# A change to a kernel

A Trainium2 kernel in raw Bass. Each change is traced through the code before it is run; then its result is given, and at the end why.

## The inputs

From the reference program:

~~~python
kernel_name = 'mk_xattn_seq_d1_seqx_r2_879c67'
_drawn_inputs = setup_inputs
def setup_inputs(seed: int=0):
    np.random.seed(seed)
    _w = jnp.asarray
    def _rec_inputs():
        import jax
        import jax.numpy as jnp
        _rk = jax.random.key(seed)
        x = 7.22e-05 + 1 * jax.random.normal(jax.random.fold_in(_rk, 1), (32, 256, 1024), jnp.float32)
        _lenS = 256 - jax.random.randint(jax.random.fold_in(_rk, 7), (32,), 0, max(1, 256 // 4) + 1, jnp.int32)
        _lenS2 = 256 - jax.random.randint(jax.random.fold_in(_rk, 8), (32,), 0, max(1, 256 // 4) + 1, jnp.int32)
        _ctx_2048P = jax.random.normal(jax.random.fold_in(_rk, 11), (32, 16, 1024), jnp.float32)
        _ctx_2048c = jax.random.dirichlet(jax.random.fold_in(_rk, 511), 0.3 * jnp.ones((16,), jnp.float32), (32, 256))
        _ctx_2048t = jnp.einsum('bsk,bkd->bsd', _ctx_2048c, _ctx_2048P)
        _ctx_2048t = _ctx_2048t * jax.lax.rsqrt(jnp.mean(jnp.square(_ctx_2048t)) + 1e-12) * 0.953939
        ctx_2048 = 4.13588e-05 + 0.999923 * (_ctx_2048t + 0.3 * jax.random.normal(jax.random.fold_in(_rk, 611), (32, 256, 1024), jnp.float32))
        return (x, ctx_2048)
    x, ctx_2048 = _rec_inputs()
    def _L0_xattn_setup():
        import jax, jax.numpy as jnp
        import numpy as np
        B, C, N = (8, 256, 1024)
        key = jax.random.key(seed)
        ks = jax.random.split(key, 7)
        s = 1.0 / np.sqrt(C)
        return {'x': jax.random.normal(ks[0], (B, C, N), dtype=jnp.float32), 'y': jax.random.normal(ks[1], (B, C, N), dtype=jnp.float32), 'w_qk': jax.random.normal(ks[2], (C, C), dtype=jnp.float32) * s, 'w_v': jax.random.normal(ks[3], (C, C), dtype=jnp.float32) * s, 'b_v': jax.random.normal(ks[4], (C,), dtype=jnp.float32) * s, 'w_t': jax.random.normal(ks[5], (C, C), dtype=jnp.float32) * s, 'b_t': jax.random.normal(ks[6], (C,), dtype=jnp.float32) * s}
    _L0_xattn_all = _L0_xattn_setup()
    _L0_xattn_in = {k: v for k, v in _L0_xattn_all.items() if k in ('w_qk', 'w_v', 'b_v', 'w_t', 'b_t')}
    del _L0_xattn_all
    return {'x': x, 'ctx_2048': ctx_2048, 'L0_xattn_w_qk': _L0_xattn_in['w_qk'], 'L0_xattn_w_v': _L0_xattn_in['w_v'], 'L0_xattn_b_v': _L0_xattn_in['b_v'], 'L0_xattn_w_t': _L0_xattn_in['w_t'], 'L0_xattn_b_t': _L0_xattn_in['b_t']}
def setup_inputs(seed=0):
    import zlib
    import numpy as np
    out = dict(_drawn_inputs(seed))
    spreads = {}
    factors = {}
    for name, (base, spread) in spreads.items():
        noise = np.random.default_rng([zlib.crc32(name.encode()), seed]).standard_normal(out[name].shape)
        drawn = base * np.exp(spread * noise) if base else spread * noise
        out[name] = jnp.asarray(drawn.astype(out[name].dtype))
    for name, factor in factors.items():
        out[name] = (out[name] * factor).astype(out[name].dtype)
    return out
~~~

## The kernel

This version passes the check below. Parts that the changes do not touch are left out, as marked.

~~~python
import concourse.bass as bass
from concourse import mybir
from concourse.alu_op_type import AluOpType as ALU
from contextlib import ExitStack
FP32 = mybir.dt.float32
FP32R = mybir.dt.float32r
ACT = mybir.ActivationFunctionType
AX = mybir.AxisListType
P = 128
Q = 32
BANK = 512
EPS = 1e-07
BIG = 3.0e38
WARM = 4
DMA = 16
Y_A11, Y_A12, Y_A22, Y_S1, Y_S2, Y_S3, Y_S4 = range(7)
B_11, B_N22, B_N21, B_T1, B_T2N, B_T4, B_T3 = range(7)
EV_S1, EV_U2, EV_U3, EV_S5 = range(4)
T_1, T_2N, T_4, T_3 = range(4)
def xattn_kernel(nc: bass.Bass, x: bass.AP, y: bass.AP, w_qk: bass.AP, w_v: bass.AP, b_v: bass.AP,
                 w_t_T: bass.AP, b_t: bass.AP, out: bass.AP):
    B, C, N = x.shape
    KT = C // P
    NT = N // P
    NP = NT // 2
    NH = N // BANK
    def by_channel(ap):
        return ap.rearrange("(k p) n -> p k n", p=P)
# ... lines 29 to 32 left out
    with ctx:
        def sb(name, shape, dt=FP32):
            return ctx.enter_context(nc.sbuf_tensor(name, shape, dt))
        def sem(name):
            return ctx.enter_context(nc.semaphore(name))
        g_hi, g_lo = sb("g_hi", [P, KT, C], FP32R), sb("g_lo", [P, KT, C], FP32R)
        wtT_hi, wtT_lo = sb("wtT_hi", [P, KT, C], FP32R), sb("wtT_lo", [P, KT, C], FP32R)
        x_sb = [sb(f"x_sb{i}", [P, KT, N]) for i in range(2)]
# ... lines 41 to 52 left out
        colsum = sb("colsum", [P, N])
        turn_buf = sb("turn_buf", [P, N])
        res = sb("res", [P, KT, N])
        sb("gap_hnT", [P, 112])
        hnT_hi, hnT_lo = sb("hnT_hi", [P, KT, C], FP32R), sb("hnT_lo", [P, KT, C], FP32R)
        bv_sb, bt_sb = sb("bv_sb", [P, KT]), sb("bt_sb", [P, KT])
        eps_wb, bias, neg_bias = sb("eps_wb", [P, KT]), sb("bias", [P, KT]), sb("neg_bias", [P, KT])
        zeros = sb("zeros", [P, C])
# ... lines 61 to 64 left out
        wv_sb = res[:, 0, KT * C:2 * KT * C].rearrange("p (k c) -> p k c", k=KT)
        wtT_sb = res[:, 1, 0:KT * C].rearrange("p (k c) -> p k c", k=KT)
        pv = ctx.enter_context(nc.psum_tensor("pv", [P, KT, N], FP32))
        row_a = ctx.enter_context(nc.psum_tensor("row_a", [P, N], FP32))
        row_b = ctx.enter_context(nc.psum_tensor("row_b", [P, N], FP32))
        left, right = slice(0, BANK), slice(BANK, N)
        bank_a, bank_e = row_a[:, left], row_a[:, right]
        bank_c, bank_b = row_b[:, left], row_b[:, right]
        wqk_in, weights_in, y_in = sem("wqk_in"), sem("weights_in"), sem("y_in")
        x_in = [sem(f"x_in{kt}") for kt in range(KT)]
        out_stored = [sem(f"out_stored{mt}") for mt in range(KT)]
        zeros_made, eps_made = sem("zeros_made"), sem("eps_made")
        setup_mm, setup_dve = sem("setup_mm"), sem("setup_dve")
        setup_y, g_split = sem("setup_y"), sem("g_split")
        a_hi_done, a_lo_done = sem("a_hi_done"), sem("a_lo_done")
        g_done, z_done = sem("g_done"), sem("z_done")
        b_done, e_done, row_a_done, row_b_done = sem("b_done"), sem("e_done"), sem("row_a_done"), sem("row_b_done")
        pv_done, w_done = sem("pv_done"), sem("w_done")
        x_hi_done, y_hi_done, x_biased = sem("x_hi_done"), sem("y_hi_done"), sem("x_biased")
        neg_b11_made, gx_hi_done, t_hi_done = sem("neg_b11_made"), sem("gx_hi_done"), sem("t_hi_done")
# ... lines 85 to 87 left out
        max_done, inv_done = sem("max_done"), sem("inv_done")
        p_lo_done, z_lo_done, acc_done = sem("p_lo_done"), sem("z_lo_done"), sem("acc_done")
        turned, s_parted, s_gathered = sem("turned"), sem("s_parted"), sem("s_gathered")
        s_summed, s_inverted, s_shared = sem("s_summed"), sem("s_inverted"), sem("s_shared")
        s_spread = sem("s_spread")
        scaled, out_ready = sem("scaled"), sem("out_ready")
        last_scaled, last_low, last_pv = sem("last_scaled"), sem("last_low"), sem("last_pv")
        x_lo_done, y_lo_done = sem("x_lo_done"), sem("y_lo_done")
        summed, t3_made, t_lo_done = sem("summed"), sem("t3_made"), sem("t_lo_done")
        block = ctx.enter_context(nc.Block())
        def run_batches(eng, first, second, middle, last):
            first(0)
            second(1)
            with eng.Fori(0, (B - 4) // 2) as i:
                middle(2 * i + 2, 0)
                middle(2 * i + 3, 1)
            middle(B - 2, 0)
            last(B - 1)
        @block.sync
        def _(sp):
            def load_x(b, par, kt):
                sp.dma_start(x_sb[par][:, kt, :], x_dram[b][:, kt, :]).then_inc(x_in[kt], DMA)
            def load_y(b):
                sp.dma_start(y_raw[:, 0, :], y_dram[b][:, 0, BANK:N]).then_inc(y_in, DMA)
                sp.dma_start(y_raw[:, 2:4, :], y_dram[b][:, 1, :].rearrange("p (h n) -> p h n", h=NH)
                             ).then_inc(y_in, DMA)
                sp.dma_start(y_raw[:, 1, :], y_dram[b][:, 0, 0:BANK]).then_inc(y_in, DMA)
            def store(b, mt):
                sp.wait_ge(out_ready, KT * b + mt + 1)
                sp.dma_start(out_dram[b][:, mt, :], res[:, mt, :]).then_inc(out_stored[mt], DMA)
            def batch(b, par, first=False, last=False):
                if not last:
                    sp.wait_ge(y_hi_done, NP * (b + 1))
                    sp.wait_ge(y_lo_done, NP * (b + 1))
                    load_y(b + 1)
                for t in range(KT):
                    if not first:
                        store(b - 1, t)
                    if not last:
                        load_x(b + 1, 1 - par, t)
            sp.dma_start(wqk_sb, by_channel(w_qk)).then_inc(wqk_in, DMA)
            for kt in range(KT):
                load_x(0, 0, kt)
            load_y(0)
            sp.dma_start(wtT_sb, by_channel(w_t_T)).then_inc(weights_in, DMA)
            sp.dma_start(wv_sb, by_channel(w_v)).then_inc(weights_in, DMA)
            with nc.allow_non_contiguous_dma(reason="256 biases, once"):
                sp.dma_start(bv_sb[:, :], b_v.rearrange("(k p) -> p k", p=P)).then_inc(weights_in, DMA)
                sp.dma_start(bt_sb[:, :], b_t.rearrange("(k p) -> p k", p=P)).then_inc(weights_in, DMA)
            run_batches(sp, lambda b: batch(b, 0, first=True), lambda b: batch(b, 1), batch,
                        lambda b: batch(b, 1, last=True))
            for q in range(KT * NH):
                mt, cols = q // NH, slice(q % NH * BANK, (q % NH + 1) * BANK)
                sp.wait_ge(out_ready, KT * (B - 1) + q + 1)
                sp.dma_start(out_dram[B - 1][:, mt, cols], res[:, mt, cols]).then_inc(out_stored[mt], DMA)
            for mt in range(KT):
                sp.wait_ge(out_stored[mt], DMA * (B - 1 + NH))
        @block.gpsimd
        def _(pool):
            def x_low(b, par, kt):
                pool.wait_ge(x_hi_done, KT * b + kt + 1)
                nc.gpsimd.tensor_tensor(x_lo[par][:, kt, :], x_sb[par][:, kt, :],
                                        x_hi[par][:, kt, :].bitcast(FP32), ALU.subtract).then_inc(x_lo_done, 1)
            def y_sums(b):
                pool.wait_ge(y_in, 3 * DMA * (b + 1))
                nc.gpsimd.tensor_tensor(y_raw[:, 4, :], y_raw[:, 0, :], y_raw[:, 3, :], ALU.add).then_inc(summed, 1)
                nc.gpsimd.tensor_tensor(y_raw[:, 6, :], y_raw[:, 0, :], y_raw[:, 1, :], ALU.add).then_inc(summed, 1)
                pool.wait_ge(summed, 4 * b + 1)
                nc.gpsimd.tensor_tensor(y_raw[:, 5, :], y_raw[:, 4, :], y_raw[:, 1, :], ALU.add).then_inc(summed, 1)
                pool.wait_ge(summed, 4 * b + 3)
                nc.gpsimd.tensor_tensor(y_raw[:, 7, :], y_raw[:, 5, :], y_raw[:, 2, :], ALU.add).then_inc(summed, 1)
            def y_low(b, t, sums=False):
                of, cols = 3 if sums else 0, slice(t * P, (t + 1) * P)
                pool.wait_ge(y_hi_done, NP * b + t + 1)
                nc.gpsimd.tensor_tensor(y_lo[:, of:, cols], y_raw[:, 1 + of:8, cols], y_hi[:, of:, cols].bitcast(FP32),
                                        ALU.subtract).then_inc(y_lo_done, 1)
            def t_three(b):
                pool.wait_ge(t_made, 3 * b + 2)
                nc.gpsimd.tensor_tensor(t_raw[:, T_3, :], neg_b11[:, :], t_raw[:, T_2N, :],
                                        ALU.subtract).then_inc(t3_made, 1)
            def t_low(b, h):
                pool.wait_ge(t_hi_done, 2 * b + h + 1)
                nc.gpsimd.tensor_tensor(gx_lo[:, 3 + 2 * h:5 + 2 * h, :], t_raw[:, 2 * h:2 * h + 2, :],
                                        gx_hi[:, 3 + 2 * h:5 + 2 * h, :].bitcast(FP32),
                                        ALU.subtract).then_inc(t_lo_done, 1)
            def batch(b, par, last=False):
                if not last:
                    y_sums(b + 1)
                    y_low(b + 1, 0)
                    for kt in range(KT):
                        x_low(b + 1, 1 - par, kt)
                    pool.wait_ge(p_lo_done, NT * (b + 1))
                    for t in range(1, NP):
                        y_low(b + 1, t)
                    t_three(b + 1)
                    t_low(b + 1, 0)
                    t_low(b + 1, 1)
            x_low(0, 0, 0)
            pool.wait_ge(a_hi_done, 1)
            pool.wait_ge(setup_y, 3)
            nc.gpsimd.tensor_tensor(y_lo[:, 0:3, 0:P], y_raw[:, 1:4, 0:P], y_hi[:, 0:3, 0:P].bitcast(FP32),
                                    ALU.subtract).then_inc(a_lo_done, 1)
            nc.gpsimd.tensor_tensor(y_raw[:, 7, :], y_raw[:, 5, :], y_raw[:, 2, :], ALU.add).then_inc(summed, 4)
            t_three(0)
            y_low(0, 0, sums=True)
            pool.wait_ge(t_lo_done, 1)
            t_low(0, 1)
            for t in range(1, NP):
                y_low(0, t)
            run_batches(pool, lambda b: batch(b, 0), lambda b: batch(b, 1), batch,
                        lambda b: batch(b, 1, last=True))
            for r in range(2):
                pool.wait_ge(last_scaled, r + 1)
                pool.wait_ge(p_hi_done, NT * B - 1 + r)
                nc.gpsimd.tensor_tensor(p_lo[r][:, :], p_sb[r][:, :], p_hi[r][:, :].bitcast(FP32),
                                        ALU.subtract).then_inc(last_low, 1)
        @block.scalar
        def _(act):
            def x_high(b, par, kt, early=False):
                act.wait_ge(x_in[kt], DMA * (b + 1))
                if not early:
                    act.wait_ge(w_done, KT * (b - 1))
                nc.scalar.activation(x_hi[par][:, kt, :], x_sb[par][:, kt, :], ACT.Copy).then_inc(x_hi_done, 1)
            def x_bias(b, par, kt):
                act.wait_ge(x_lo_done, KT * b + kt + 1)
                nc.scalar.activation(x_sb[par][:, kt, :], x_sb[par][:, kt, :], ACT.Identity,
                                     bias=bias[:, kt:kt + 1]).then_inc(x_biased, 1)
            def y_high(b, t, first=False, sums=False):
                of, cols = 3 if sums else 0, slice(t * P, (t + 1) * P)
                act.wait_ge(summed, 4 * (b + 1))
                if not first:
                    act.wait_ge(row_b_done, NP * (b - 1) + t + 1)
                nc.scalar.activation(y_hi[:, of:, cols], y_raw[:, 1 + of:8, cols], ACT.Copy).then_inc(y_hi_done, 1)
            def gx_high(b, first=False):
                act.wait_ge(g_done, 4 * b + 1)
                if not first:
# ... lines 224 to 232 left out
            def t_high(b, h):
                act.wait_ge(t_made, 3 * b + 2 + h)
                if h:
                    act.wait_ge(t3_made, b + 1)
                nc.scalar.activation(gx_hi[:, 3 + 2 * h:5 + 2 * h, :], t_raw[:, 2 * h:2 * h + 2, :],
                                     ACT.Copy).then_inc(t_hi_done, 1)
            def z_high(b, h, first=False):
                act.wait_ge(z_done, 2 * b + h + 1)
                src = pv[:, h, :] if first else (row_b, row_a)[h][:, :]
                nc.scalar.activation(z_hi[:, h * NP:(h + 1) * NP, :],
                                     src.rearrange("p (t o) -> p t o", t=NP), ACT.Copy).then_inc(z_hi_done, 1)
            def copy_b(b, t, n, to, scale):
                act.wait_ge(b_done, 3 * (NP * b + t) + n + 1)
                nc.scalar.activation(ev[:, to, :], bank_b, ACT.Copy, scale=scale).then_inc(b_copied, 1)
# ... lines 247 to 249 left out
            def exponent(b, t, r):
                j = 2 * t + r
                act.wait_ge(max_done, NT * b + j + 1)
                nc.scalar.activation(p_sb[r][:, :], p_sb[r][:, :], ACT.Exp, scale=-1.0,
                                     bias=neg_max[:, j:j + 1], accum_out=row_sum[:, j:j + 1]).then_inc(exp_done, 1)
            def p_high(b, t, r, first=False):
                j = 2 * t + r
                act.wait_ge(inv_done, NT * b + j + 1)
                if t > 0 or not first:
                    act.wait_ge(pv_done, NT * b + j - 1)
                nc.scalar.activation(p_hi[r][:, :], p_sb[r][:, :], ACT.Copy,
                                     scale=row_inv[:, j:j + 1]).then_inc(p_hi_done, 1)
            def p_scaled(b, t, r):
                j = 2 * t + r
                act.wait_ge(acc_done, NT * b + j + 1)
                nc.scalar.activation(p_sb[r][:, :], p_sb[r][:, :], ACT.Copy,
                                     scale=row_inv[:, j:j + 1]).then_inc(last_scaled, 1)
            def pair(b, par, t, first=False, second=False, last=False):
                if t == 0:
                    act.wait_ge(t_lo_done, 2 * b + 1)
                if t == 1 and first:
                    z_high(0, 1, first=True)
                copy_b(b, t, 0, EV_S1, -1.0)
                if t == 0:
                    copy_b(b, t, 1, EV_U2, -1.0)
                    act.wait_ge(t_lo_done, 2 * b + 2)
                    copy_e(b, t)
                    if first:
                        y_high(0, 2, first=True)
                        z_high(0, 0, first=True)
                elif t == 1:
                    copy_e(b, t)
                    copy_b(b, t, 1, EV_U2, -1.0)
                    if first:
                        p_high(b, 0, 0, first)
                    p_high(b, t - 1, 1, first)
                else:
                    p_high(b, t - 1, 1, first)
                    copy_e(b, t)
                    copy_b(b, t, 1, EV_U2, -1.0)
                if t == 1 and not first and not last:
                    y_high(b + 1, 0)
                if t >= 2 and not last:
                    x_high(b + 1, 1 - par, t - 2, early=first)
                copy_b(b, t, 2, EV_U3, 1.0)
                if t == 0 and first:
                    y_high(0, 3, first=True)
                if t < 2 and not first:
                    x_bias(b, par, t)
                exponent(b, t, 0)
                exponent(b, t, 1)
                if t > 0 or not first:
                    p_high(b, t, 0, first)
                if t == 2 and not last:
                    if first:
                        y_high(b + 1, 0)
                    y_high(b + 1, 1)
                if t == NP - 1 and last:
                    p_scaled(b, t, 0)
                if t == NP - 1:
                    p_high(b, t, 1, first)
                if t == NP - 1 and last:
                    p_scaled(b, t, 1)
            def batch(b, par, first=False, last=False):
                for t in range(NP):
                    pair(b, par, t, first, last=last)
                if not last:
                    y_high(b + 1, 2)
                    gx_high(b + 1)
                    t_high(b + 1, 0)
                    if first:
                        act.wait_ge(setup_dve, 5)
                        for kt in range(KT):
                            x_bias(0, 0, kt)
                    t_high(b + 1, 1)
                    z_high(b + 1, 0)
                    z_high(b + 1, 1)
            for kt in range(KT):
                x_high(0, 0, kt, early=True)
            act.wait_ge(y_in, 3 * DMA)
            nc.scalar.activation(y_hi[:, 0:3, 0:P], y_raw[:, 1:4, 0:P], ACT.Copy).then_inc(a_hi_done, 1)
            gx_high(0, first=True)
            y_high(0, 0, first=True, sums=True)
            t_high(0, 0)
            y_high(0, 1, first=True)
            t_high(0, 1)
            run_batches(act, lambda b: batch(b, 0, first=True), lambda b: batch(b, 1), batch,
                        lambda b: batch(b, 1, last=True))
        @block.vector
        def _(dve):
            setup_steps = [0]
            def setup(ins):
                setup_steps[0] += 1
                ins.then_inc(setup_dve, 1)
                dve.wait_ge(setup_dve, setup_steps[0])
            def b_low(b, k, of, src, sign):
                dve.wait_ge(gx_hi_done, 3 * b + k + 1)
                hi = gx_hi[:, of, :].bitcast(FP32)
                if sign > 0:
                    nc.vector.tensor_tensor(gx_lo[:, of, :], src, hi, ALU.subtract).then_inc(gx_lo_done, 1)
                else:
                    nc.vector.scalar_tensor_tensor(out=gx_lo[:, of, :], in0=src, scalar=-1.0, in1=hi, op0=ALU.mult,
                                                   op1=ALU.subtract).then_inc(gx_lo_done, 1)
            h_ps = pv[:, 0, KT * C:2 * KT * C].rearrange("p (k c) -> p k c", k=KT)
            wb_ps = pv[:, 1, 0:KT]
# ... lines 355 to 379 left out
            def z_low(b, h):
                dve.wait_ge(z_hi_done, 2 * b + h + 1)
                rows = slice(h * NP, (h + 1) * NP)
                src = (row_b, row_a)[h][:, :] if b > 0 else pv[:, h, :]
                nc.vector.tensor_tensor(z_lo[:, rows, :], src.rearrange("p (t o) -> p t o", t=NP),
                                        z_hi[:, rows, :].bitcast(FP32), ALU.subtract).then_inc(z_lo_done, 1)
            def energy_out(b, t, r):
                j = 2 * t + r
                if r == 0:
                    dve.wait_ge(row_a_done, NP * b + t + 1)
                    dve.wait_ge(b_copied, 3 * (NP * b + t) + 2)
                else:
                    dve.wait_ge(row_b_done, NP * b + t + 1)
                    dve.wait_ge(b_copied, 3 * (NP * b + t) + 3)
                    dve.wait_ge(e_copied, NP * b + t + 1)
                if b > 0 or t > 0:
                    dve.wait_ge(acc_done, NT * b + j - 1)
                    dve.wait_ge(p_lo_done, NT * b + j - 1)
                nc.vector.tensor_tensor_reduce(out=p_sb[r][:, :], in0=(row_a, row_b)[r][:, :],
                                               in1=ev[:, 2 * r:2 * r + 2, :].rearrange("p k n -> p (k n)"),
                                               scale=1.0, scalar=BIG, op0=ALU.add, op1=ALU.min,
                                               accum_out=neg_max[:, j:j + 1]).then_inc(max_done, 1)
# ... lines 402 to 447 left out
            def scale(b, mt):
                dve.wait_ge(s_spread, b + 1)
                dve.wait_ge(pv_done, NT * (b + 1))
                nc.vector.scalar_tensor_tensor(out=pv[:, mt, :], in0=pv[:, mt, :], scalar=eps_wb[:, mt:mt + 1],
                                               in1=turn_buf[:, :], op0=ALU.add,
                                               op1=ALU.mult).then_inc(scaled, 1)
            def finish(b, mt):
                dve.wait_ge(w_done, KT * b + mt + 1)
                dve.wait_ge(x_biased, KT * b + mt + 1)
                if b > 0:
                    dve.wait_ge(out_stored[mt], DMA * b)
                nc.vector.scalar_tensor_tensor(out=res[:, mt, :], in0=pv[:, mt, :], scalar=neg_bias[:, mt:mt + 1],
                                               in1=x_sb[b % 2][:, mt, :], op0=ALU.max,
                                               op1=ALU.add).then_inc(out_ready, 1)
            def scale_quarter(b, q):
                mt, cols = q // NH, slice(q % NH * BANK, (q % NH + 1) * BANK)
                dve.wait_ge(s_spread, b + 1)
                dve.wait_ge(last_pv, mt + 1)
                nc.vector.scalar_tensor_tensor(out=pv[:, mt, cols], in0=pv[:, mt, cols], scalar=eps_wb[:, mt:mt + 1],
                                               in1=turn_buf[:, cols], op0=ALU.add, op1=ALU.mult).then_inc(scaled, 1)
            def finish_quarter(b, q):
                mt, cols = q // NH, slice(q % NH * BANK, (q % NH + 1) * BANK)
                dve.wait_ge(w_done, KT * b + q + 1)
                dve.wait_ge(x_biased, KT * b + mt + 1)
                dve.wait_ge(out_stored[mt], DMA * b)
                nc.vector.scalar_tensor_tensor(out=res[:, mt, cols], in0=pv[:, mt, cols],
                                               scalar=neg_bias[:, mt:mt + 1], in1=x_sb[b % 2][:, mt, cols],
                                               op0=ALU.max, op1=ALU.add).then_inc(out_ready, 1)
            def pair(b, t):
                energy_out(b, t, 0)
                energy_out(b, t, 1)
                if t == 0 and b == 0:
                    z_low(0, 0)
                row_inverse(b, t, 0)
                column_sum(b, t, 0)
                if t == 0 and b > 0:
                    finish(b - 1, 0)
                row_inverse(b, t, 1)
                column_sum(b, t, 1)
                if t == 0 and b > 0:
                    finish(b - 1, 1)
                if b == B - 1 and t == NP - 1:
                    turn(b)
                if t == 0 and b == 0:
                    z_low(0, 1)
                if b < B - 1 or t < NP - 1:
                    p_low(b, t, 0)
                    p_low(b, t, 1)
                if t == 2 and b == 0:
                    setup(nc.vector.tensor_copy(wtT_hi[:, :, :], wtT_sb))
                    setup(nc.vector.tensor_tensor(wtT_lo[:, :, :], wtT_sb, wtT_hi[:, :, :].bitcast(FP32),
                                                  ALU.subtract))
            def batch(b):
                for t in range(NP):
                    pair(b, t)
                if b == B - 1:
                    col_inverse(b)
                    return
                turn(b)
                gx_parts(b + 1)
                col_inverse(b)
                scale(b, 0)
                scale(b, 1)
                z_low(b + 1, 0)
                z_low(b + 1, 1)
            nc.vector.memset(zeros[:, :], 0.0).then_inc(zeros_made, 1)
            nc.vector.memset(s_part[0:Q, P // Q, :], EPS).then_inc(eps_made, 1)
            for ct in range(KT):
                g_ps = pv[:, 0, ct * BANK:ct * BANK + C]
                dve.wait_ge(setup_mm, ct + 1)
                nc.vector.tensor_copy(g_hi[:, ct, :], g_ps).then_inc(g_split, 1)
                dve.wait_ge(g_split, 2 * ct + 1)
                nc.vector.tensor_tensor(g_lo[:, ct, :], g_ps, g_hi[:, ct, :].bitcast(FP32),
                                        ALU.subtract).then_inc(g_split, 1)
            dve.wait_ge(x_hi_done, KT)
            nc.vector.tensor_tensor(x_lo[0][:, KT - 1, :], x_sb[0][:, KT - 1, :],
                                    x_hi[0][:, KT - 1, :].bitcast(FP32), ALU.subtract).then_inc(x_lo_done, 1)
            dve.wait_ge(y_in, 3 * DMA)
            nc.vector.tensor_tensor(y_raw[:, 4, :], y_raw[:, 0, :], y_raw[:, 3, :], ALU.add).then_inc(setup_y, 1)
            nc.vector.tensor_tensor(y_raw[:, 6, :], y_raw[:, 0, :], y_raw[:, 1, :], ALU.add).then_inc(setup_y, 1)
            dve.wait_ge(setup_y, 1)
            nc.vector.tensor_tensor(y_raw[:, 5, :], y_raw[:, 4, :], y_raw[:, 1, :], ALU.add).then_inc(setup_y, 1)
            gx_parts(0, first=True)
            dve.wait_ge(t_hi_done, 1)
            nc.vector.tensor_tensor(gx_lo[:, 3:5, :], t_raw[:, 0:2, :], gx_hi[:, 3:5, :].bitcast(FP32),
                                    ALU.subtract).then_inc(t_lo_done, 1)
            setup(nc.vector.tensor_tensor(bias[:, :], bt_sb[:, :], wb_ps, ALU.subtract))
            setup(nc.vector.tensor_scalar(neg_bias[:, :], bias[:, :], -1.0, None, ALU.mult))
            setup(nc.vector.tensor_scalar(eps_wb[:, :], wb_ps, EPS, None, ALU.mult))
            dve.wait_ge(eps_made, 1)
            for b in range(B):
                batch(b)
            for q in range(KT * NH):
                scale_quarter(B - 1, q)
            for q in range(KT * NH):
                finish_quarter(B - 1, q)
        @block.tensor
        def _(pe):
            def cols_of(h):
                return slice(h * BANK, (h + 1) * BANK)
            def rows_of(tile):
                return slice(tile * P, (tile + 1) * P)
            def product(dst, t, ya, gb, start):
                for n, (a, g) in enumerate(((y_hi, gx_hi), (y_hi, gx_lo), (y_lo, gx_hi))):
                    last = nc.tensor.matmul(dst, a[:, ya, rows_of(t)], g[:, gb, :], start=start and n == 0,
                                            stop=n == 2, skip_group_check=not start)
                return last
            def p1(b, t, first=False):
                if first:
                    pe.wait_ge(a_lo_done, 1)
                else:
                    pe.wait_ge(y_lo_done, NP * b + t + 1)
                if t == 0:
                    pe.wait_ge(gx_lo_done, 3 * b + 1)
                    if not first:
                        pe.wait_ge(z_lo_done, 2 * b + 1)
                else:
                    pe.wait_ge(max_done, NT * b + 2 * t)
                product(bank_b, t, Y_A11, B_11, True).then_inc(b_done, 1)
            def p6(b, t):
                if t == 0:
                    pe.wait_ge(t_lo_done, 2 * b + 1)
                pe.wait_ge(b_copied, 3 * (NP * b + t) + 1)
                product(bank_b, t, Y_S2, B_T2N, False).then_inc(b_done, 1)
            def p7(b, t):
                if t == 0:
                    pe.wait_ge(t_lo_done, 2 * b + 2)
                pe.wait_ge(b_copied, 3 * (NP * b + t) + 2)
                product(bank_b, t, Y_S3, B_T3, False).then_inc(b_done, 1)
            def p5(b, t, first=False):
                if t == 0 and first:
                    pe.wait_ge(t_lo_done, 1)
                elif t == 0:
                    pe.wait_ge(z_lo_done, 2 * b + 2)
                product(bank_e, t, Y_S1, B_T1, True).then_inc(e_done, 1)
            def p3(b, t):
                if t == 0:
                    pe.wait_ge(gx_lo_done, 3 * b + 3)
# ... lines 586 to 589 left out
            def p4(b, t):
                product(bank_c, t, Y_A22, B_T4, True).then_inc(row_b_done, 1)
            g_blocks = ((0, 0, bank_c), (0, 1, bank_b), (1, 1, bank_a), (1, 0, bank_e))
            def g_block(par, k):
# ... lines 594 to 598 left out
                last.then_inc(g_done, 1)
            def z_half(par, h, first=False):
                dst = pv[:, h, :] if first else (row_b, row_a)[h][:, :]
                for i in range(NP):
                    for kt in range(KT):
                        for n, (v, w) in enumerate(((x_hi, hnT_hi), (x_hi, hnT_lo), (x_lo, hnT_hi))):
                            last = nc.tensor.matmul(dst[:, i * C:(i + 1) * C], v[par][:, kt, rows_of(h * NP + i)],
                                                    w[:, kt, :], start=(kt == 0 and n == 0),
                                                    stop=(kt == KT - 1 and n == 2))
                last.then_inc(z_done, 1)
            def w_block(par, mt, h):
                for kt in range(KT):
                    for n, (w, v) in enumerate(((wtT_hi, x_hi), (wtT_lo, x_hi), (wtT_hi, x_lo))):
                        last = nc.tensor.matmul(pv[:, mt, cols_of(h)], w[:, kt, rows_of(mt)],
                                                v[par][:, kt, cols_of(h)], start=False,
                                                stop=(kt == KT - 1 and n == 2), skip_group_check=True)
                return last
            def w_half(b, par, k):
                mt, h = k // NH, k % NH
                if h == 0:
                    pe.wait_ge(scaled, KT * b + mt + 1)
                last = w_block(par, mt, h)
                if h == NH - 1:
                    last.then_inc(w_done, 1)
            def pv_pass(b, t, r, n, first=False):
                j = t + NP * r
                z, p = ((z_hi, p_hi), (z_lo, p_hi), (z_hi, p_lo))[n]
                if n != 1:
                    pe.wait_ge((p_hi_done, None, p_lo_done)[n], NT * b + 2 * t + r + 1)
                for mt in range(KT):
                    if t + r + n == 0 and first:
                        pe.wait_ge(z_lo_done, mt + 1)
                    elif t + r + n == 0:
                        pe.wait_ge(out_ready, KT * (b - 1) + mt + 1)
                    for h in range(NH):
                        last = nc.tensor.matmul(pv[:, mt, cols_of(h)], z[:, j, rows_of(mt)], p[r][:, cols_of(h)],
                                                start=(t + r + n == 0), stop=(t == NP - 1 and r == 1 and n == 2))
                if n == 2:
                    last.then_inc(pv_done, 1)
            def very_first_pair():
                pe.wait_ge(t_made, 1)
                p1(0, 0, first=True)
                pe.wait_ge(setup_dve, 2)
                z_half(0, 0, first=True)
                pe.wait_ge(gx_lo_done, 3)
                p2(0, 0)
                pe.wait_ge(y_lo_done, 1)
                p5(0, 0, first=True)
                p6(0, 0)
                p7(0, 0)
                p3(0, 0).then_inc(row_a_done, 1)
                p4(0, 0)
                pe.wait_ge(setup_dve, 5)
                z_half(0, 1, first=True)
            def first_pair(b, par):
# ... lines 654 to 661 left out
                for k in range(1, KT * NH):
                    w_half(b - 1, 1 - par, k)
            def next_pair(b, t, first=False):
                p1(b, t)
                p5(b, t)
# ... lines 667 to 679 left out
            def batch(b, par, first=False, last=False):
                if first:
                    very_first_pair()
                else:
                    first_pair(b, par)
                for t in range(1, NP):
                    next_pair(b, t, first)
                if not last:
                    pe.wait_ge(x_lo_done, KT * (b + 2))
                    pe.wait_ge(max_done, NT * (b + 1))
                    for k in range(4):
                        g_block(1 - par, k)
                if last:
                    for n in range(2):
                        pv_pass(b, NP - 1, 0, n)
                    for n in range(2):
                        pv_pass(b, NP - 1, 1, n)
                    for r in range(2):
                        pe.wait_ge(last_low, r + 1)
                        for mt in range(KT):
                            for h in range(NH):
                                last_mm = nc.tensor.matmul(pv[:, mt, cols_of(h)], z_hi[:, NP - 1 + NP * r, rows_of(mt)],
                                                           p_lo[r][:, cols_of(h)], start=False, stop=(r == 1))
                            if r == 1:
                                last_mm.then_inc(last_pv, 1)
                else:
                    for r in range(2):
                        for n in range(3):
                            pv_pass(b, NP - 1, r, n)
                    pe.wait_ge(gx_lo_done, 3 * (b + 2))
                    z_half(1 - par, 0)
                    z_half(1 - par, 1)
# ... lines 712 to 715 left out
            for ct in range(KT):
                for kt in range(KT):
                    last = nc.tensor.matmul(pv[:, 0, ct * BANK:ct * BANK + C], wqk_sb[:, kt, rows_of(ct)],
                                            wqk_sb[:, kt, :], start=(kt == 0), stop=(kt == KT - 1))
                last.then_inc(setup_mm, 1)
            for kt in range(KT):
                pe.wait_ge(g_split, 2 * kt + 2)
                pe.wait_ge(x_hi_done, kt + 1)
                for half, h, dst in g_blocks:
# ... lines 725 to 728 left out
            for half, h, dst in g_blocks:
                for kt in range(KT):
                    last = nc.tensor.matmul(dst, g_hi[:, kt, rows_of(half)], x_lo[0][:, kt, cols_of(h)],
                                            start=False, stop=(kt == KT - 1))
                last.then_inc(g_done, 1)
            pe.wait_ge(weights_in, 4 * DMA)
            for ct in range(KT):
                for kt in range(KT):
                    nc.tensor.matmul(pv[:, 0, KT * C + ct * C:KT * C + (ct + 1) * C], wv_sb[:, kt, rows_of(ct)],
                                     wtT_sb[:, kt, :], start=(kt == 0), stop=(kt == KT - 1))
            for mt in range(KT):
                for kt in range(KT):
                    last = nc.tensor.matmul(pv[:, 1, mt:mt + 1], wtT_sb[:, kt, rows_of(mt)], bv_sb[:, kt:kt + 1],
                                            start=(kt == 0), stop=(kt == KT - 1))
            last.then_inc(setup_mm, 1)
            run_batches(pe, lambda b: batch(b, 0, first=True), lambda b: batch(b, 1), batch,
                        lambda b: batch(b, 1, last=True))
            for q in range(KT * NH):
                pe.wait_ge(scaled, KT * (B - 1) + q + 1)
                w_block(1, q // NH, q % NH).then_inc(w_done, 1)
def kernel(x, ctx_2048, L0_xattn_w_qk, L0_xattn_w_v, L0_xattn_b_v, L0_xattn_w_t, L0_xattn_b_t):
    import numpy as np
    import concourse.bacc as bacc
    from concourse.bass_utils import run_bass_kernel_spmd
    nc = bacc.Bacc("TRN2", target_bir_lowering=False, num_devices=1)
    given = {
        "x": x, "y": ctx_2048, "w_qk": L0_xattn_w_qk, "w_v": L0_xattn_w_v, "b_v": L0_xattn_b_v,
        "w_t_T": np.asarray(L0_xattn_w_t).T, "b_t": L0_xattn_b_t,
    }
    arrays, aps = {}, []
    for name, value in given.items():
        a = np.ascontiguousarray(value)
        arrays[name] = a
        aps.append(nc.dram_tensor(name, a.shape, mybir.dt.from_np(a.dtype), kind="ExternalInput").ap())
    aps.append(nc.dram_tensor("out", arrays["x"].shape, FP32, kind="ExternalOutput").ap())
    xattn_kernel(nc, *aps)
    result = run_bass_kernel_spmd(nc, [arrays], core_ids=[0])
    return result.results[0]["out"]
~~~

## The check

Each version is built for the chip and then run in the instruction-level simulator with its race detector on. The run must end, and the outputs must be finite and agree with the reference within bounds. A version can fail by a data race, a semaphore race, a deadlock, NaN or inf, wrong values, a read of memory that it has not written, or a refusal by the build. The simulator fills memory that was never written with NaN and refuses most reads of bytes that still belong to an earlier tile.

## Change 1, to the kernel above

~~~diff
--- before.py
+++ after.py
@@ -92,6 +92,8 @@
         s_spread = sem("s_spread")
         scaled, out_ready = sem("scaled"), sem("out_ready")
         last_scaled, last_low, last_pv = sem("last_scaled"), sem("last_low"), sem("last_pv")
+        w_apart, apart_added, last_bent = sem("w_apart"), sem("apart_added"), sem("last_bent")
+        last_out = [sem(f"last_out{q}") for q in range(4)]
         x_lo_done, y_lo_done = sem("x_lo_done"), sem("y_lo_done")
         summed, t3_made, t_lo_done = sem("summed"), sem("t3_made"), sem("t_lo_done")
         block = ctx.enter_context(nc.Block())
@@ -136,12 +138,12 @@
                 sp.dma_start(bt_sb[:, :], b_t.rearrange("(k p) -> p k", p=P)).then_inc(weights_in, DMA)
             run_batches(sp, lambda b: batch(b, 0, first=True), lambda b: batch(b, 1), batch,
                         lambda b: batch(b, 1, last=True))
-            for q in range(KT * NH):
-                mt, cols = q // NH, slice(q % NH * BANK, (q % NH + 1) * BANK)
-                sp.wait_ge(out_ready, KT * (B - 1) + q + 1)
+            for q, n, mt, cols in ((3, 1, 1, right), (0, 1, 0, left), (1, 1, 0, right), (2, 1, 1, slice(0, C)),
+                                   (2, 2, 1, slice(C, BANK))):
+                sp.wait_ge(last_out[q], n)
                 sp.dma_start(out_dram[B - 1][:, mt, cols], res[:, mt, cols]).then_inc(out_stored[mt], DMA)
             for mt in range(KT):
-                sp.wait_ge(out_stored[mt], DMA * (B - 1 + NH))
+                sp.wait_ge(out_stored[mt], DMA * (B + 1 + mt))
         @block.gpsimd
         def _(pool):
             def x_low(b, par, kt):
@@ -182,6 +184,7 @@
                     t_three(b + 1)
                     t_low(b + 1, 0)
                     t_low(b + 1, 1)
+            nc.gpsimd.memset(zeros[:, :], 0.0).then_inc(zeros_made, 1)
             x_low(0, 0, 0)
             pool.wait_ge(a_hi_done, 1)
             pool.wait_ge(setup_y, 3)
@@ -190,7 +193,6 @@
             nc.gpsimd.tensor_tensor(y_raw[:, 7, :], y_raw[:, 5, :], y_raw[:, 2, :], ALU.add).then_inc(summed, 4)
             t_three(0)
             y_low(0, 0, sums=True)
-            pool.wait_ge(t_lo_done, 1)
             t_low(0, 1)
             for t in range(1, NP):
                 y_low(0, t)
@@ -201,6 +203,9 @@
                 pool.wait_ge(p_hi_done, NT * B - 1 + r)
                 nc.gpsimd.tensor_tensor(p_lo[r][:, :], p_sb[r][:, :], p_hi[r][:, :].bitcast(FP32),
                                         ALU.subtract).then_inc(last_low, 1)
+            pool.wait_ge(last_bent, 1)
+            nc.gpsimd.tensor_tensor(res[:, 0, left], res[:, 0, left], x_sb[1][:, 0, left],
+                                    ALU.add).then_inc(last_out[0], 1)
         @block.scalar
         def _(act):
             def x_high(b, par, kt, early=False):
@@ -267,9 +272,9 @@
             def pair(b, par, t, first=False, second=False, last=False):
                 if t == 0:
                     act.wait_ge(t_lo_done, 2 * b + 1)
+                copy_b(b, t, 0, EV_S1, -1.0)
                 if t == 1 and first:
                     z_high(0, 1, first=True)
-                copy_b(b, t, 0, EV_S1, -1.0)
                 if t == 0:
                     copy_b(b, t, 1, EV_U2, -1.0)
                     act.wait_ge(t_lo_done, 2 * b + 2)
@@ -294,15 +299,16 @@
                 copy_b(b, t, 2, EV_U3, 1.0)
                 if t == 0 and first:
                     y_high(0, 3, first=True)
-                if t < 2 and not first:
+                if t == 2 and first:
+                    y_high(1, 0)
+                    y_high(1, 1)
+                if t < 2 and not first and (t == 1 or not last):
                     x_bias(b, par, t)
                 exponent(b, t, 0)
                 exponent(b, t, 1)
                 if t > 0 or not first:
                     p_high(b, t, 0, first)
-                if t == 2 and not last:
-                    if first:
-                        y_high(b + 1, 0)
+                if t == 2 and not last and not first:
                     y_high(b + 1, 1)
                 if t == NP - 1 and last:
                     p_scaled(b, t, 0)
@@ -335,6 +341,11 @@
             t_high(0, 1)
             run_batches(act, lambda b: batch(b, 0, first=True), lambda b: batch(b, 1), batch,
                         lambda b: batch(b, 1, last=True))
+            act.wait_ge(out_stored[0], DMA * (B - 1))
+            for h in range(NH):
+                cols = slice(h * BANK, (h + 1) * BANK)
+                act.wait_ge(w_done, KT * (B - 1) + h + 1)
+                nc.scalar.activation(res[:, 0, cols], pv[:, 0, cols], ACT.Relu, bias=bias[:, 0:1]).then_inc(last_bent, 1)
         @block.vector
         def _(dve):
             setup_steps = [0]
@@ -463,16 +474,18 @@
                 mt, cols = q // NH, slice(q % NH * BANK, (q % NH + 1) * BANK)
                 dve.wait_ge(s_spread, b + 1)
                 dve.wait_ge(last_pv, mt + 1)
-                nc.vector.scalar_tensor_tensor(out=pv[:, mt, cols], in0=pv[:, mt, cols], scalar=eps_wb[:, mt:mt + 1],
-                                               in1=turn_buf[:, cols], op0=ALU.add, op1=ALU.mult).then_inc(scaled, 1)
-            def finish_quarter(b, q):
-                mt, cols = q // NH, slice(q % NH * BANK, (q % NH + 1) * BANK)
-                dve.wait_ge(w_done, KT * b + q + 1)
-                dve.wait_ge(x_biased, KT * b + mt + 1)
-                dve.wait_ge(out_stored[mt], DMA * b)
-                nc.vector.scalar_tensor_tensor(out=res[:, mt, cols], in0=pv[:, mt, cols],
-                                               scalar=neg_bias[:, mt:mt + 1], in1=x_sb[b % 2][:, mt, cols],
-                                               op0=ALU.max, op1=ALU.add).then_inc(out_ready, 1)
+                nc.vector.scalar_tensor_tensor(out=pv[:, mt, cols] if q < 3 else colsum[:, left], in0=pv[:, mt, cols],
+                                               scalar=eps_wb[:, mt:mt + 1], in1=turn_buf[:, cols], op0=ALU.add,
+                                               op1=ALU.mult).then_inc(scaled, 1)
+            def add_apart(b):
+                dve.wait_ge(w_apart, 1)
+                dve.wait_ge(scaled, KT * b + 4)
+                nc.vector.tensor_tensor(bank_c, bank_c, colsum[:, left], ALU.add).then_inc(apart_added, 1)
+            def finish_part(b, src, cols, done):
+                dve.wait_ge(x_biased, KT * b + 1)
+                dve.wait_ge(out_stored[1], DMA * b)
+                nc.vector.scalar_tensor_tensor(out=res[:, 1, cols], in0=src, scalar=neg_bias[:, 1:2],
+                                               in1=x_sb[b % 2][:, 1, cols], op0=ALU.max, op1=ALU.add).then_inc(done, 1)
             def pair(b, t):
                 energy_out(b, t, 0)
                 energy_out(b, t, 1)
@@ -510,7 +523,6 @@
                 scale(b, 1)
                 z_low(b + 1, 0)
                 z_low(b + 1, 1)
-            nc.vector.memset(zeros[:, :], 0.0).then_inc(zeros_made, 1)
             nc.vector.memset(s_part[0:Q, P // Q, :], EPS).then_inc(eps_made, 1)
             for ct in range(KT):
                 g_ps = pv[:, 0, ct * BANK:ct * BANK + C]
@@ -531,6 +543,7 @@
             dve.wait_ge(t_hi_done, 1)
             nc.vector.tensor_tensor(gx_lo[:, 3:5, :], t_raw[:, 0:2, :], gx_hi[:, 3:5, :].bitcast(FP32),
                                     ALU.subtract).then_inc(t_lo_done, 1)
+            dve.wait_ge(setup_mm, KT + 2)
             setup(nc.vector.tensor_tensor(bias[:, :], bt_sb[:, :], wb_ps, ALU.subtract))
             setup(nc.vector.tensor_scalar(neg_bias[:, :], bias[:, :], -1.0, None, ALU.mult))
             setup(nc.vector.tensor_scalar(eps_wb[:, :], wb_ps, EPS, None, ALU.mult))
@@ -539,8 +552,16 @@
                 batch(b)
             for q in range(KT * NH):
                 scale_quarter(B - 1, q)
-            for q in range(KT * NH):
-                finish_quarter(B - 1, q)
+            add_apart(B - 1)
+            dve.wait_ge(apart_added, 1)
+            finish_part(B - 1, bank_c, right, last_out[3])
+            dve.wait_ge(last_bent, 2)
+            nc.vector.tensor_tensor(res[:, 0, right], res[:, 0, right], x_sb[1][:, 0, right],
+                                    ALU.add).then_inc(last_out[1], 1)
+            dve.wait_ge(w_done, KT * (B - 1) + 3)
+            for h in range(NH):
+                cols = slice(h * C, (h + 1) * C)
+                finish_part(B - 1, pv[:, 1, cols], cols, last_out[2])
         @block.tensor
         def _(pe):
             def cols_of(h):
@@ -606,12 +627,13 @@
                                                     w[:, kt, :], start=(kt == 0 and n == 0),
                                                     stop=(kt == KT - 1 and n == 2))
                 last.then_inc(z_done, 1)
-            def w_block(par, mt, h):
+            def w_block(par, mt, h, apart=None):
+                to = pv[:, mt, cols_of(h)] if apart is None else apart
                 for kt in range(KT):
                     for n, (w, v) in enumerate(((wtT_hi, x_hi), (wtT_lo, x_hi), (wtT_hi, x_lo))):
-                        last = nc.tensor.matmul(pv[:, mt, cols_of(h)], w[:, kt, rows_of(mt)],
-                                                v[par][:, kt, cols_of(h)], start=False,
-                                                stop=(kt == KT - 1 and n == 2), skip_group_check=True)
+                        last = nc.tensor.matmul(to, w[:, kt, rows_of(mt)], v[par][:, kt, cols_of(h)],
+                                                start=(apart is not None and kt + n == 0),
+                                                stop=(kt == KT - 1 and n == 2), skip_group_check=apart is None)
                 return last
             def w_half(b, par, k):
                 mt, h = k // NH, k % NH
@@ -638,6 +660,11 @@
             def very_first_pair():
                 pe.wait_ge(t_made, 1)
                 p1(0, 0, first=True)
+                for mt in range(KT):
+                    for kt in range(KT):
+                        last = nc.tensor.matmul(pv[:, 1, mt:mt + 1], wtT_sb[:, kt, rows_of(mt)], bv_sb[:, kt:kt + 1],
+                                                start=(kt == 0), stop=(kt == KT - 1))
+                last.then_inc(setup_mm, 1)
                 pe.wait_ge(setup_dve, 2)
                 z_half(0, 0, first=True)
                 pe.wait_ge(gx_lo_done, 3)
@@ -734,16 +761,14 @@
             pe.wait_ge(weights_in, 4 * DMA)
             for ct in range(KT):
                 for kt in range(KT):
-                    nc.tensor.matmul(pv[:, 0, KT * C + ct * C:KT * C + (ct + 1) * C], wv_sb[:, kt, rows_of(ct)],
-                                     wtT_sb[:, kt, :], start=(kt == 0), stop=(kt == KT - 1))
-            for mt in range(KT):
-                for kt in range(KT):
-                    last = nc.tensor.matmul(pv[:, 1, mt:mt + 1], wtT_sb[:, kt, rows_of(mt)], bv_sb[:, kt:kt + 1],
-                                            start=(kt == 0), stop=(kt == KT - 1))
+                    last = nc.tensor.matmul(pv[:, 0, KT * C + ct * C:KT * C + (ct + 1) * C], wv_sb[:, kt, rows_of(ct)],
+                                            wtT_sb[:, kt, :], start=(kt == 0), stop=(kt == KT - 1))
             last.then_inc(setup_mm, 1)
             run_batches(pe, lambda b: batch(b, 0, first=True), lambda b: batch(b, 1), batch,
                         lambda b: batch(b, 1, last=True))
-            for q in range(KT * NH):
+            pe.wait_ge(max_done, NT * B)
+            w_block(1, 1, 1, apart=bank_c).then_inc(w_apart, 1)
+            for q in range(3):
                 pe.wait_ge(scaled, KT * (B - 1) + q + 1)
                 w_block(1, q // NH, q % NH).then_inc(w_done, 1)
 def kernel(x, ctx_2048, L0_xattn_w_qk, L0_xattn_w_v, L0_xattn_b_v, L0_xattn_w_t, L0_xattn_b_t):
~~~

### Trace

1. Hunks in order.
 - New semaphores `w_apart`, `apart_added`, `last_bent`, `last_out[0..3]`.
 - SP's last stores: five DMAs gated by `last_out[q]`, final waits `DMA * (B + 1 + mt)`.
 - Pool: takes over the `zeros` memset; `pool.wait_ge(t_lo_done, 1)` before `t_low(0, 1)` goes; a tail add on `res[:, 0, left]` appears.
 - ACT: `copy_b` moves ahead of `z_high(0, 1)`; `y_high(1, 0)` and `y_high(1, 1)` come earlier in batch 0; `x_bias` for kt 0 of the last batch goes; a Relu tail is added.
 - DVE: quarter 3 of the scale goes to `colsum`; `add_apart`, `finish_part`; the `zeros` memset goes; a wait on `setup_mm` KT + 2 is added.
 - PE: `w_block` gains `apart`; the `wb_ps` matmuls move into `very_first_pair`; the h product gets its own increment; the tail is reordered.

2. Sizes: B=32, C=256, N=1024, so KT=2, NT=8, NP=4, NH=2. Stores on `out_stored[0]`: 31 + 2 = 33 = B+1. On `out_stored[1]`: 31 + 3 = 34 = B+2. The final waits match. `last_out[2]` gets two increments, both from DVE in order, and SP waits 1 then 2, for columns 0:256 and 256:512. `finish_part` writes `h * C` to `(h+1) * C`, the same ranges.

3. Is the `zeros` memset still signalled? Pool increments `zeros_made` by 1, as DVE did. A GpSimd write to SBUF is legal. The readers lie in left-out lines, so nothing more is claimed.

4. Removed wait on Pool. Who increments `t_lo_done` in setup? DVE does, after `dve.wait_ge(t_hi_done, 1)`, writing `gx_lo[:, 3:5, :]`. Pool does, in `t_low(0, 1)`, after `pool.wait_ge(t_hi_done, 2)`, writing `gx_lo[:, 5:7, :]`. Before the change Pool held its own instruction until the DVE increment had arrived, so value 1 always meant h=0.

5. Does another chain put Pool's increment after DVE's? Pool's earlier work is the `zeros` memset, `x_low(0, 0, 0)` (waits `x_hi_done` 1), the `a_lo_done` subtraction (waits `a_hi_done`, `setup_y` 3), the add into `y_raw[:, 7, :]`, `t_three(0)` (waits `t_made` 2) and `y_low(0, 0)` (waits `y_hi_done` 1). Then `t_hi_done` 2 comes from ACT's `t_high(0, 1)`, which waits `t_made` 3 and `t3_made` 1. By the printed code DVE's `gx_parts(0, first=True)` call precedes its `t_lo` subtraction, and the `t_made` increments are not printed after that subtraction. ACT waits for nothing that DVE does after `t_hi_done` 1: between its two `t_high` calls stands only `y_high(0, 1, first=True)`, which waits `summed` 4, from Pool. So no printed edge leads from the DVE increment to the Pool increment.

6. Who waits at 1? PE in `p5`: `if t == 0 and first: pe.wait_ge(t_lo_done, 1)`, then it reads `gx_lo[:, B_T1, :]`, index 3, DVE's half. ACT in `pair` t=0 also waits 2*0+1 = 1. Could PE be protected by another wait? It has waited `gx_lo_done` 3 and `setup_dve` 2. The first comes with the parts 0 to 2; the bias `setup` steps, 3 to 5 by `pe.wait_ge(setup_dve, 5)`, come only after DVE's `t_lo` instruction. `y_lo_done` 1 comes from Pool's `y_low(0, 0)`, before its `t_low`. None covers DVE's half. Value 1 may therefore be reached by Pool's increment alone while `gx_lo[:, 3:5, :]` is unwritten. The engines are independent queues joined only by semaphores, so this is a wait that two different increments can meet. It is a real fault in ordering even if a usual timing has DVE first.

7. Could the wait at 2 repair it? `p7` waits 2, but it comes after `p5` and `p6`, both of which read DVE's half (B_T1, B_T2N). Both run too early for that.

8. `setup_mm`: 2 from the first products, 3 from the h product, 4 from the `wb_ps` group. DVE waits KT + 2 = 4 before `bias`. PE reaches that group after `p1(0, 0, first=True)`, which needs `t_made` 1, `a_lo_done` and `gx_lo_done` 1, all reached before DVE's new wait. No cycle. `wb_ps` is in bank 2 of `pv`; `z_half(0, 0)` uses banks 0 and 1, and `z_half(0, 1)` waits `setup_dve` 5. That closes the reads.

9. ACT order in batch 0, t=1: `copy_b` waits `b_done` 4, from PE's `p1(0, 1)`, which waits `max_done` 2 and `y_lo_done` 2. `z_low(0, 1)` on DVE waits for `z_high(0, 1)` but stands behind both `energy_out(0, 0, r)`. No cycle.
 Early `y_high(1, 0)` waits `summed` 8, fed by the `y_in` loads that need `y_hi_done` 4 and `y_lo_done` 4, both available after `y_high(0, 3)` at t=0. It waits `row_b_done` 1 and 2 for PE's old reads. This closes too.

10. Tail. `x_biased` in batch 31 gets one increment (kt 1), and `finish_part` waits KT*31 + 1 = 63. It matches. max(pv, -bias) + x + bias equals relu(pv + bias) + x, so raw `x_sb[1][:, 0, :]` is the right operand.
 `w_apart` writes `bank_c` after `max_done` 256, DVE's last read of `row_b`. `add_apart` has one PSUM input, the other in SBUF, and waits `w_apart` and `scaled` 62+4. Quarters 0 to 2 use `w_done` 63 to 65; ACT waits 63 and 64, DVE 65. The Pool add touches SBUF only and waits `last_bent` 1. Whether `col_inverse` still needs `colsum` is in left-out lines.

11. Weighing. The tail and the moved matmuls hold by printed waits. The dropped `pool.wait_ge(t_lo_done, 1)` leaves increments from DVE and Pool unordered while PE and ACT wait at 1. That exists in every schedule's ordering graph, early in batch 0. The underlying read of `gx_lo[:, 3, :]` is a data race by consequence, but the ambiguous wait is the root and is expected to be reported first. The forecast is a semaphore race.

Verdict before the run: it fails with a semaphore race (chance of passing: 6 in 100).

### Result

The version failed with a semaphore race.

~~~text
SemaphoreRace: Activation (I-449) waits for semaphore $164 t_lo_done >= 1, which can be met by DVE (I-1327) (incremented it to 1) and also by Pool (I-216) (incremented it to 2): on hardware the wait may pass after either.
~~~

## Trying a fix

Steps 4 to 6 found this fault: `t_lo_done >= 1` on Activation, `pair`'s wait `2 * b + 1` at b = 0, can be met by DVE's increment to 1 or Pool's `t_low(0, 1)`, recorded as 2. The repair here restores DVE-before-Pool order, which also covers `p5`.

~~~diff
--- before.py
+++ after.py
@@ -194,4 +194,5 @@
             t_three(0)
             y_low(0, 0, sums=True)
+            pool.wait_ge(t_lo_done, 1)
             t_low(0, 1)
             for t in range(1, NP):
~~~

Pool's increment now follows DVE's, so a count of 1 always means `gx_lo[:, 3:5, :]` is written. DVE reaches that increment before its new wait for `setup_mm` 4, and the printed Pool work it needs comes before the restored wait, so no cycle shows. The remaining risk is a second fault among the untouched parts of the change: readers of `zeros`, `colsum` or `bank_c` in left-out lines. A pass is the likelier outcome. Chance of passing: 85 in 100.

The patched version passed the check.

The pass confirms that ordering Pool's increment after DVE's is enough for the check; the patched version was not run on a chip. The patch cures the fault, and `p6`, whose wait at t=0 has the same count of 1, is covered too. It gives up one part of the change: Pool's `t_low(0, 1)` can no longer overlap DVE's subtraction into `gx_lo[:, 3:5, :]`. No other place needs mending in the printed lines.

## Why change 1 failed

The message names two increments that can each meet one wait. The rule that decides the case is this: an increment that a wait does not count, but that could meet it in place of one that it counts, must be ordered after that wait or after the increments that it counts. Before the change `pool.wait_ge(t_lo_done, 1)` supplied the second order.

A chip could meet the fault. The Trainium skill's big-picture page says the engines run in parallel and synchronise only through semaphores. If Pool were first, PE's `p5` could pass and read `gx_lo[:, B_T1, :]` before DVE wrote it. Whether a chip's timing ever does so was not run.

The trace in hindsight. The forecast was right. Steps 4 to 6 decided it, and they hold. The message names the ACT wait; step 6 lists it second, after PE's in `p5`, where the data is read, and leaves out the wait at 1 in `p6`, though step 7 notes its read. Steps 5 and 6 lean on left-out lines for where `t_made`, `gx_lo_done` and the first two `setup_dve` increments are made, and steps 3 and 10 mark their own gaps. The patched version leaves the store counts, the moved `wb_ps` matmuls and the tail as the change made them, so its pass supports steps 2 and 8 to 10 for the simulator, without testing any of those hunks alone.

To carry over. When a wait is removed from an engine that shares a counting semaphore with another engine, check whether that wait alone ordered their increments. Then look at every wait for the lower value and ask which bytes it is meant to guarantee.
